# A change to a kernel

A Trainium2 kernel in Tile for eight cores. Each change is traced through the code before it is run; then its result is given, and at the end why.

## The inputs

From the reference program:

~~~python
kernel_name = 'mk_decoder_postln_d1_seqx_r8_ae8476'
~~~

The reference program's inputs, by name, type and shape, before any split over the cores:

~~~text
x: bfloat16 [16, 56, 128]
ctx_1024: bfloat16 [16, 1500, 128]
mask_1x1xSxS2_ff0: bfloat16 [1, 1, 56, 1500]
L0_attn_Wq: bfloat16 [128, 128]
L0_attn_bq: bfloat16 [128]
L0_attn_Wk: bfloat16 [128, 128]
L0_attn_bk: bfloat16 [128]
L0_attn_Wv: bfloat16 [128, 128]
L0_attn_bv: bfloat16 [128]
L0_attn_Wo: bfloat16 [128, 128]
L0_attn_bo: bfloat16 [128]
L0_attn_slopes: bfloat16 [16]
L0_xattn_Wq: bfloat16 [128, 128]
L0_xattn_bq: bfloat16 [128]
L0_xattn_Wk: bfloat16 [128, 128]
L0_xattn_bk: bfloat16 [128]
L0_xattn_Wv: bfloat16 [128, 128]
L0_xattn_bv: bfloat16 [128]
L0_xattn_Wo: bfloat16 [128, 128]
L0_xattn_bo: bfloat16 [128]
L0_ffn_shared_w1: bfloat16 [512, 128]
L0_ffn_shared_b1: bfloat16 [512]
L0_ffn_shared_w2: bfloat16 [128, 512]
L0_ffn_shared_b2: bfloat16 [128]
L0_ffn_router_w: bfloat16 [8, 128]
L0_ffn_router_b: bfloat16 [8]
L0_ffn_spec_w1: bfloat16 [8, 512, 128]
L0_ffn_spec_b1: bfloat16 [8, 512]
L0_ffn_spec_w2: bfloat16 [8, 128, 512]
L0_ffn_spec_b2: bfloat16 [8, 128]
~~~

## The kernel

This version passes the check below.

~~~python
import math
import ml_dtypes
import numpy as np
import concourse.bass as bass
import concourse.tile as tile
from concourse import mybir
BF = mybir.dt.bfloat16
F32 = mybir.dt.float32
AF = mybir.ActivationFunctionType
ALU = mybir.AluOpType
AX = mybir.AxisListType
NB = 2
Q = 56
TOK = NB * Q
D = 128
KT = 12
KP = 125
SK = 1500
NE = 8
FF = 512
REM = 12
EPS = 1e-5
GROUPS = [list(range(8))]
CORES = ("core_a", "core_b", "hbm")
def input_shard_spec():
    return {
        "x": (CORES, None, None),
        "ctx_1024": (CORES, None, None),
        "L0_ffn_spec_w1": (CORES, None, None),
        "L0_ffn_spec_w2": (CORES, None, None),
    }
def _tables():
    p = np.arange(128)
    own = ((p[:, None] % 64) // 8 == np.arange(8)[None, :]).astype(np.float32)
    kpos = np.zeros((128, 64), np.float32)
    lim = np.zeros((128, 2), np.float32)
    for base in (0, 64):
        kpos[base, :Q] = np.arange(Q) - (Q - 1)
        kpos[base + 1, :Q] = np.arange(Q)
        lim[base, 1] = 3e38
        lim[base + 1, 0] = -3e38
    m4 = ((p[:, None] % 32) // 8 == np.arange(4)[None, :]).astype(np.float32)
    eq = (p[:, None] % 64 == np.arange(Q)[None, :]).astype(np.float32)
    bt = np.concatenate([np.eye(128, dtype=np.float32), own, kpos, lim, m4, eq], axis=1)
    return bt.astype(ml_dtypes.bfloat16)
LO, HI = 1e-25, 1e20
SLOW = (3, 6, 9, 13, 16, 18)
FOLD = (2, 5, 8, 11)
COUNTS = ((2 * Q, 0, 2, SK // 2), (Q, 2, 2, 32), (128, 4, 4, 224))
def kernel(tc, ins, outs):
    nc = tc.nc
    PE, DVE, ACT, POOL, SP = nc.tensor, nc.vector, nc.scalar, nc.gpsimd, nc.sync
    ins = {k: v[tuple(slice(None) for _ in v.shape)] for k, v in ins.items()}
    out = outs[0][:, :, :]
    bt_np = _tables()
    bt_d = nc.inline_tensor(bt_np, name="bt_tab")
    NBT = bt_np.shape[1]
    with (
        tc.sbuf_pool(name="cst", bufs=1) as cst,
        tc.sbuf_pool(name="wrk", bufs=1) as wrk,
        tc.sbuf_pool(name="prob", bufs=3) as prob,
        tc.manual_schedule(),
    ):
        psA_cm = tc.psum_pool(name="psA", bufs=1)
        psA = psA_cm.__enter__()
        def bank(slot, name, dtype=F32):
            return psA.tile([128, 512] if dtype == F32 else [128, 1024], dtype, name=name, tag=f"a{slot}", bufs=1)
        bt = cst.tile([128, NBT], BF, name="bt")
        x_sb = cst.tile([TOK, D], BF, name="x_sb")
        w1 = [cst.tile([128, D], BF, name=f"w1_{i}") for i in range(4)]
        w2 = [cst.tile([128, D], BF, name=f"w2_{i}") for i in range(4)]
        ctxT = [cst.tile([128, SK], BF, name=f"ctxT{b}") for b in range(NB)]
        ctxr = cst.tile([NB * REM, D], BF, name="ctxr")
        bcol = [cst.tile([128, 1], BF, name=f"bcol{i}") for i in range(6)]
        sl = cst.tile([128, 8], BF, name="sl")
        msk = cst.tile([2 * Q, SK // 2], BF, name="msk")
        mskt = cst.tile([128, len(FOLD) * KP], BF, name="mskt")
        rtw = cst.tile([NE, D], BF, name="rtw")
        shw1 = cst.tile([128, 4, D], BF, name="shw1")
        shw2 = cst.tile([128, FF], BF, name="shw2")
        spw1 = cst.tile([128, 4, D], BF, name="spw1")
        spw2 = cst.tile([128, FF], BF, name="spw2")
        zrow = cst.tile([128, 3, D], BF, name="zrow")
        b2m = cst.tile([128, D], BF, name="b2m")
        b1r = cst.tile([128, D], BF, name="b1r")
        ones = cst.tile([128, 32], BF, name="ones")
        one0 = cst.tile([128, TOK], BF, name="one0")
        epsc = cst.tile([128, 1], F32, name="epsc")
        mhalf = cst.tile([128, 1], F32, name="mhalf")
        xT = wrk.tile([128, NB, 64], BF, name="xT")
        v1 = wrk.tile([128, 16, NB, 9], BF, name="v1")
        combp = wrk.tile([128, 128], BF, name="combp")
        warmer = cst.tile([128, 512], BF, name="warmer")
        SP.dma_start(out=x_sb[:], in_=ins["x"].rearrange("b q d -> (b q) d"))
        ACT.dma_start(out=bt[:], in_=bt_d[:, :])
        SP.dma_start(out=w1[0][:], in_=ins["L0_attn_Wq"])
        ACT.dma_start(out=w1[1][:], in_=ins["L0_attn_Wk"])
        ACT.preload_act_table_set("natural_log_exp_and_others")
        SP.dma_start(out=w1[2][:], in_=ins["L0_attn_Wv"])
        SP.dma_start(out=w2[1][:], in_=ins["L0_xattn_Wk"])
        SP.dma_start_transpose(out=ctxT[0][:, :SK - REM], in_=ins["ctx_1024"][0, :SK - REM])
        ACT.dma_start(out=w1[3][:], in_=ins["L0_attn_Wo"])
        ACT.dma_start(out=w2[2][:], in_=ins["L0_xattn_Wv"])
        SP.dma_start(out=ctxr[:], in_=ins["ctx_1024"][:, SK - REM:])
        SP.dma_start(out=w2[0][:], in_=ins["L0_xattn_Wq"])
        for h in range(2):
            SP.dma_start(out=msk[Q * h:Q * h + Q], in_=ins["mask_1x1xSxS2_ff0"][0, 0, :, SK // 2 * h:SK // 2 * (h + 1)])
        SP.dma_start(out=spw1[:], in_=ins["L0_ffn_spec_w1"][0].rearrange("(c p) d -> p c d", c=4))
        SP.dma_start(out=spw2[:], in_=ins["L0_ffn_spec_w2"][0])
        SP.dma_start_transpose(out=ctxT[1][:, :SK - REM], in_=ins["ctx_1024"][1, :SK - REM])
        SP.dma_start(out=shw1[:], in_=ins["L0_ffn_shared_w1"].rearrange("(c p) d -> p c d", c=4))
        SP.dma_start(out=shw2[:], in_=ins["L0_ffn_shared_w2"])
        SP.dma_start(out=w2[3][:], in_=ins["L0_xattn_Wo"])
        for r in range(2):
            SP.dma_start(out=mskt[64 * r:64 * r + Q].rearrange("q (t k) -> q t k", k=KP),
                         in_=ins["mask_1x1xSxS2_ff0"][0, 0].rearrange("q (t s k) -> q t s k", s=3, k=KP)[:, :, 2])
        def bias_col(i, n):
            POOL.dma_start(out=bcol[i][:], in_=ins[n].unsqueeze(1))
        for r in range(2):
            POOL.dma_start(out=sl[64 * r:64 * r + 64, :],
                           in_=ins["L0_attn_slopes"][8 * r:8 * r + 8].unsqueeze(0).to_broadcast([64, 8]))
        bias_col(0, "L0_attn_bq")
        bias_col(1, "L0_attn_bk")
        bias_col(2, "L0_attn_bv")
        bias_col(3, "L0_xattn_bk")
        DVE.memset(zrow[:], 0.0)
        POOL.dma_start(out=zrow[0:1, 0], in_=ins["L0_attn_bo"].unsqueeze(0))
        slr = cst.tile([128, 8, Q], BF, name="slr")
        lim = bt[:, 200:202]
        POOL.tensor_scalar(out=slr[:], in0=sl[:].unsqueeze(2).to_broadcast([128, 8, Q]), scalar1=lim[:, 0:1],
                           scalar2=lim[:, 1:2], op0=ALU.max, op1=ALU.min)
        bias_col(4, "L0_xattn_bq")
        bias_col(5, "L0_xattn_bv")
        DVE.memset(xT[:], 0.0)
        DVE.memset(v1[:], 0.0)
        for b in range(NB):
            DVE.memset(v1[64 * b:64 * b + Q, :, b, 8:9], 1.0)
        DVE.memset(epsc[:], EPS)
        DVE.memset(one0[:], 0.0)
        DVE.memset(one0[0:1, :], 1.0)
        DVE.memset(b1r[:], 0.0)
        DVE.memset(b2m[:], 0.0)
        DVE.memset(combp[:], 0.0)
        DVE.memset(combp[:, 8:9], 1.0)
        DVE.memset(ones[:], 1.0)
        DVE.memset(mhalf[:], -0.5)
        DVE.memset(warmer[:], 0.0)
        POOL.dma_start(out=zrow[0:1, 1], in_=ins["L0_xattn_bo"].unsqueeze(0))
        POOL.dma_start(out=b2m[0:8], in_=ins["L0_ffn_spec_b2"])
        POOL.dma_start(out=b2m[8:9], in_=ins["L0_ffn_shared_b2"].unsqueeze(0))
        POOL.dma_start(out=zrow[0:1, 2, :NE], in_=ins["L0_ffn_router_b"].unsqueeze(0))
        POOL.dma_start(out=rtw[:], in_=ins["L0_ffn_router_w"])
        POOL.dma_start(out=b1r[0:4], in_=ins["L0_ffn_shared_b1"].rearrange("(c p) -> c p", c=4))
        POOL.dma_start(out=b1r[4:36], in_=ins["L0_ffn_spec_b1"].rearrange("e (c p) -> (e c) p", c=4))
        o = 0
        ident = bt[:, o:o + 128]; o += 128
        own8 = bt[:, o:o + 8]; o += 8
        kpos = bt[:, o:o + 64]; o += 64
        lim = bt[:, o:o + 2]; o += 2
        m4 = bt[:, o:o + 4]; o += 4
        eq = bt[:, o:o + Q]; o += Q
        bv2 = cst.tile([128, TOK], BF, name="bv2")
        POOL.tensor_copy(out=bv2[:], in_=bcol[5][:].to_broadcast([128, TOK]))
        eqr = cst.tile([128, 8, Q], BF, name="eqr")
        POOL.tensor_copy(out=eqr[:], in_=eq.unsqueeze(1).to_broadcast([128, 8, Q]))
        cnt = wrk.tile([128, 8], F32, name="cnt")
        want = wrk.tile([128, 8], F32, name="want")
        raw = wrk.tile([2 * Q, 2], F32, name="raw")
        junk = wrk.tile([128, SK // 2], BF, name="junk")
        POOL.memset(cnt[:], 0.0)
        POOL.memset(want[:], 0.0)
        for p, c, n, v in COUNTS:
            POOL.memset(want[:p, c:c + n], float(v))
        band = cst.tile([128, 36, TOK], BF, name="band")
        for e in range(9):
            POOL.tensor_copy(out=band[:, 4 * e:4 * e + 4],
                             in_=ident[:, 4 * e:4 * e + 4].unsqueeze(2).to_broadcast([128, 4, TOK]))
        def ln_stats(r, name):
            st = wrk.tile([TOK, 6], F32, name=name + "_st")
            mv = wrk.tile([TOK, 2], F32, name=name + "_mv")
            DVE.bn_stats(out=st[:], in_=r)
            DVE.bn_aggr(out=mv[:], in_=st[:])
            return mv
        def rstd_act(mv, name):
            rs = wrk.tile([TOK, 1], F32, name=name + "_rs")
            lv = wrk.tile([TOK, 1], F32, name=name + "_lv")
            ACT.activation(out=lv[:], in_=mv[:, 1:2], func=AF.Ln, bias=epsc[:TOK, 0:1])
            ACT.activation(out=rs[:], in_=lv[:], func=AF.Exp, scale=-0.5)
            return rs
        def normalise(mv, rs, r, o):
            DVE.tensor_scalar(out=o, in0=r, scalar1=mv[:, 0:1], scalar2=rs[:, 0:1], op0=ALU.subtract, op1=ALU.mult)
        def w_T(slot, w, name, evict):
            pt = bank(slot, name + "_p", BF)
            PE.transpose(pt[:, :D], w[:], ident)
            t = cst.tile([128, D], BF, name=name)
            evict(t[:], pt[:, :D])
            return t[:]
        def by_dve(o, i):
            DVE.tensor_copy(out=o, in_=i)
        def by_act(o, i):
            ACT.activation(out=o, in_=i, func=AF.Copy)
        def q_scale(qps, bias, name):
            qs = wrk.tile([128, TOK], BF, name=name + "_s")
            DVE.tensor_scalar(out=qs[:], in0=qps, scalar1=bias, scalar2=1.0 / math.sqrt(8.0), op0=ALU.add, op1=ALU.mult)
            return qs
        def q_block(qs, b, name):
            t = wrk.tile([128, 8, Q], BF, name=f"{name}_{b}")
            DVE.tensor_tensor(out=t[:], in0=qs[:, Q * b:Q * b + Q].unsqueeze(1).to_broadcast([128, 8, Q]),
                              in1=own[:], op=ALU.mult)
            return t
        def warm(slot, n, w=128):
            scratch = bank(slot, "scratch")
            for _ in range(n):
                PE.matmul(scratch[:, :w], ident, warmer[:, :w], start=True, stop=True)
        own = cst.tile([128, 8, Q], BF, name="own")
        k2 = [cst.tile([128, SK], BF, name=f"k2_{b}") for b in range(NB)]
        v2 = [cst.tile([KP, KT, D], BF, name=f"v2_{b}") for b in range(NB)]
        def keys(slot, b, h, evict):
            t = bank(slot, f"pk2_{b}{h}")
            PE.matmul(t[:, :500], wk2T, ctxT[b][:, 500 * h:500 * h + 500], start=True, stop=True)
            if evict == "act":
                ACT.activation(out=k2[b][:, 500 * h:500 * h + 500], in_=t[:, :500], func=AF.Identity, bias=bcol[3][:, 0:1])
            else:
                DVE.tensor_scalar(out=k2[b][:, 500 * h:500 * h + 500], in0=t[:, :500], scalar1=bcol[3][:, 0:1],
                                  scalar2=None, op0=ALU.add)
        def values_mm(b, h, t):
            for i in range(4):
                k = 4 * h + i
                PE.matmul(t[:KP, 128 * i:128 * i + 128], ctxT[b][:, KP * k:KP * k + KP], wv2T, start=True, stop=True)
        def values_out(b, h, t):
            DVE.tensor_copy(out=v2[b][:, 4 * h:4 * h + 4].rearrange("p t d -> p (t d)"), in_=t[:KP, :])
        px = bank(0, "px", BF)
        PE.transpose(px[:, :TOK], x_sb[:], ident[:TOK, :TOK])
        DVE.tensor_copy(out=xT[:, :, :Q], in_=px[:, :TOK].rearrange("p (b q) -> p b q", b=NB))
        wqT = w_T(1, w1[0], "wqT", by_dve)
        DVE.tensor_copy(out=own[:], in_=own8.unsqueeze(2).to_broadcast([128, 8, Q]))
        wkT = w_T(2, w1[1], "wkT", by_act)
        xTf = xT[:].rearrange("p b q -> p (b q)")
        pq = bank(4, "pq")
        PE.matmul(pq[:, :128], wqT, xTf, start=True, stop=True)
        pk = bank(5, "pk")
        PE.matmul(pk[:, :128], wkT, xTf, start=True, stop=True)
        kT = wrk.tile([128, NB, 64], BF, name="kT")
        qs1 = wrk.tile([128, NB, Q], BF, name="qs1")
        DVE.tensor_scalar(out=qs1[:], in0=pq[:, :128].rearrange("p (b q) -> p b q", b=NB)[:, :, :Q], scalar1=bcol[0][:, 0:1],
                          scalar2=1.0 / math.sqrt(8.0), op0=ALU.add, op1=ALU.mult)
        ACT.activation(out=kT[:].rearrange("p b q -> p (b q)"), in_=pk[:, :128], func=AF.Identity, bias=bcol[1][:, 0:1])
        qs1f = qs1[:].rearrange("p b q -> p (b q)")
        qb1 = [q_block(qs1f, b, "qb1") for b in range(NB)]
        wvT = w_T(3, w1[2], "wvT", by_act)
        s1 = [bank(6 + r, f"s1_{r}") for r in range(2)]
        def self_scores(b):
            for r in range(2):
                PE.matmul(s1[r][64 * b:64 * b + 64, :448], kT[64 * r:64 * r + 64, b],
                          qb1[b][64 * r:64 * r + 64].rearrange("p h q -> p (h q)"), start=True, stop=False)
        self_scores(0)
        pv = bank(0, "pv")
        PE.matmul(pv[:, :D], xTf, wvT, start=True, stop=True)
        self_scores(1)
        for r in range(2):
            for b in range(NB):
                PE.matmul(s1[r][64 * b:64 * b + 64, :448], kpos[64 * r:64 * r + 64, :],
                          slr[64 * r:64 * r + 64].rearrange("p h q -> p (h q)"), start=False, stop=True)
        for b in range(NB):
            DVE.tensor_copy(out=v1[64 * b:64 * b + Q, :, b, 0:8], in_=pv[64 * b:64 * b + Q, :D].rearrange("p (h d) -> p h d", d=8))
        p1 = wrk.tile([128, 2, 8, Q], BF, name="p1")
        for r in range(2):
            ACT.activation(out=p1[:, r].rearrange("p h q -> p (h q)"), in_=s1[r][:, :448], func=AF.Exp)
        wk2T = w_T(1, w2[1], "wk2T", by_dve)
        woT = w_T(2, w1[3], "woT", by_dve)
        prx = bank(3, "prx", BF)
        PE.transpose(prx[:, :NB * REM], ctxr[:], ident[:NB * REM, :NB * REM])
        for b in range(NB):
            DVE.tensor_copy(out=ctxT[b][:, SK - REM:], in_=prx[:, REM * b:REM * b + REM])
        wv2T = w_T(4, w2[2], "wv2T", by_dve)
        wq2T = w_T(0, w2[0], "wq2T", by_dve)
        pn = bank(5, "pn")
        for r in range(2):
            for h in range(8):
                e = 8 * r + h
                PE.matmul(pn[:Q, 18 * e:18 * e + 18], p1[:, r, h], v1[:, e].rearrange("p b n -> p (b n)"), start=True, stop=True)
        pn4 = pn[:Q, :288].rearrange("p (h b n) -> p h b n", h=16, b=NB)
        rd1 = wrk.tile([Q, 16, NB], F32, name="rd1")
        DVE.reciprocal(out=rd1[:], in_=pn4[:, :, :, 8])
        on1 = wrk.tile([Q, NB, 16, 8], BF, name="on1")
        DVE.tensor_tensor(out=on1[:].rearrange("p b h d -> p h b d"), in0=pn4[:, :, :, 0:8],
                          in1=rd1[:].unsqueeze(3).to_broadcast([Q, 16, NB, 8]), op=ALU.mult)
        keys(6, 0, 0, "act")
        keys(7, 0, 1, "act")
        pot = bank(2, "pot", BF)
        for b in range(NB):
            PE.transpose(pot[:, Q * b:Q * b + Q], on1[:, b].rearrange("p h d -> p (h d)"), ident[:Q, :Q])
        oT = wrk.tile([128, TOK], BF, name="oT")
        DVE.tensor_scalar(out=oT[:], in0=pot[:, :TOK], scalar1=bcol[2][:, 0:1], scalar2=None, op0=ALU.add)
        po1 = bank(3, "po1")
        PE.matmul(po1[:TOK, :D], ident[:TOK, :TOK], x_sb[:], start=True, stop=False)
        PE.matmul(po1[:TOK, :D], one0[:], zrow[:, 0], start=False, stop=False)
        keys(1, 0, 2, "act")
        PE.matmul(po1[:TOK, :D], oT[:], woT, start=False, stop=True)
        mv1 = ln_stats(po1[:TOK, :D], "ln1")
        rs1 = rstd_act(mv1, "ln1")
        r1 = wrk.tile([TOK, D], F32, name="r1")
        DVE.tensor_copy(out=r1[:], in_=po1[:TOK, :D])
        pm = bank(4, "pm", BF)
        for t in range(KT // 2):
            PE.transpose(pm[:KP, 128 * t:128 * t + 2 * Q], msk[:, KP * t:KP * t + KP], ident[:2 * Q, :2 * Q])
        em = cst.tile([KP, 2, KT // 2, Q], BF, name="em")
        ACT.activation(out=em[:].rearrange("p a t q -> p t a q"),
                       in_=pm[:KP, :768].rearrange("p (t c) -> p t c", t=KT // 2)[:, :, :2 * Q].rearrange("p t (a q) -> p t a q", a=2),
                       func=AF.Exp)
        em = em[:].rearrange("p a t q -> p (a t) q")
        x1b = wrk.tile([TOK, D], BF, name="x1b")
        normalise(mv1, rs1, r1[:], x1b[:])
        tv = [bank(h, f"pv2_{h}") for h in range(2)]
        values_mm(0, 0, tv[0])
        values_mm(0, 1, tv[1])
        px1 = bank(3, "px1", BF)
        PE.transpose(px1[:, :TOK], x1b[:], ident[:TOK, :TOK])
        x1T = wrk.tile([128, TOK], BF, name="x1T")
        DVE.tensor_copy(out=x1T[:], in_=px1[:, :TOK])
        keys(5, 1, 0, "act")
        pq2 = bank(2, "pq2")
        PE.matmul(pq2[:, :TOK], wq2T, x1T[:], start=True, stop=True)
        qs2 = q_scale(pq2[:, :TOK], bcol[4][:, 0:1], "qb2")
        qb2 = [q_block(qs2, 0, "qb2")]
        mskc = cst.tile([128, len(FOLD) * KP], BF, name="mskc")
        for r in range(2):
            DVE.tensor_scalar(out=mskc[64 * r:64 * r + Q], in0=mskt[64 * r:64 * r + Q], scalar1=-3e38, scalar2=None, op0=ALU.max)
        keys(4, 1, 1, "act")
        warm(6, 4, 448)
        for h in range(2):
            values_out(0, h, tv[h])
        psA_cm.__exit__(None, None, None)
        class Hidden:
            def __init__(self, sfx, reuse):
                self.sfx, self.tiles = sfx, {}
                self.cm = tc.psum_pool(name="psH" + sfx, bufs=1, reuse_waits=reuse)
                self.pool = self.cm.__enter__()
            def bias(self, e):
                self.tiles[e] = self.bank(f"ph{e}")
                PE.matmul(self.tiles[e][:, :448], b1r[:], band[:, 4 * e:4 * e + 4].rearrange("p c t -> p (c t)"),
                          start=True, stop=False, skip_group_check=True)
            def bank(self, name):
                return self.pool.tile([128, 512], F32, name=name + self.sfx, tag="h", bufs=6)
            def close(self):
                self.cm.__exit__(None, None, None)
        def finish(r2, mv2, sfx, fast, hid, smalls):
            rs2 = rstd_act(mv2, "ln2" + sfx)
            ACT.preload_act_table(AF.Gelu_apprx_tanh)
            hp = hid.tiles
            def small(name, dtype=F32):
                return smalls.tile([128, 512] if dtype == F32 else [128, 1024], dtype, name=name, tag="sm", bufs=2)
            def weights(e):
                return sh_w[:] if e == 0 else all_w[:, e - 1]
            hg = {}
            accs2 = [wrk.tile([TOK, D], F32, name=f"acc{i}" + sfx) for i in range(2)]
            def expert_h(e):
                for c in range(4):
                    PE.matmul(hp[e][:, TOK * c:TOK * c + TOK], weights(e)[:, 128 * c:128 * c + 128], x2T[:, 0],
                              start=False, stop=(c == 3), skip_group_check=True)
                hg[e] = wrk.tile([128, 4, TOK], BF, name=f"hg{e}" + sfx)
                ACT.activation(out=hg[e][:].rearrange("p c t -> p (c t)"), in_=hp[e][:, :448], func=AF.Gelu_apprx_tanh)
            def expert_y(e):
                py = small(f"py{e}" + sfx) if e < 4 else hid.bank(f"py{e}")
                ys = py[:TOK, :D]
                for c in range(4):
                    PE.matmul(ys, hg[e][:, c], weights(e)[:, FF + 128 * c:FF + 128 * c + 128],
                              start=(c == 0), stop=(c == 3 and e > 0))
                if e == 0:
                    PE.matmul(ys, combT[:], b2m[:], start=False, stop=True)
                    DVE.tensor_tensor(out=accs2[1][:], in0=ys, in1=accs2[1][:], op=ALU.add)
                elif e == 2:
                    DVE.tensor_scalar(out=accs2[1][:], in0=ys, scalar1=comb[:, 1:2], scalar2=None, op0=ALU.mult)
                else:
                    if e == 8:
                        DVE.tensor_tensor(out=accs2[0][:], in0=accs2[0][:], in1=accs2[1][:], op=ALU.add)
                    a = accs2[0 if e in (1, 3, 4, 6, 8) else 1]
                    DVE.scalar_tensor_tensor(out=accm[:] if e == 8 else a[:], in0=ys, scalar=comb[:, e - 1:e],
                                             in1=x2[:] if e == 1 else a[:], op0=ALU.mult, op1=ALU.add)
            x2b = wrk.tile([TOK, D], BF, name="x2b" + sfx)
            normalise(mv2, rs2, r2, x2b[:])
            x2 = wrk.tile([TOK, D], F32, name="x2" + sfx)
            POOL.tensor_scalar(out=x2[:], in0=r2, scalar1=mv2[:, 0:1], scalar2=rs2[:, 0:1], op0=ALU.subtract, op1=ALU.mult)
            x2l = wrk.tile([TOK, D], BF, name="x2l" + sfx)
            POOL.tensor_tensor(out=x2l[:], in0=x2[:], in1=x2b[:], op=ALU.subtract)
            px2 = small("px2", BF)
            PE.transpose(px2[:, :TOK], x2b[:], ident[:TOK, :TOK])
            if fast:
                DVE.tensor_reduce(out=total[:], in_=pflag[0:1, :8], axis=AX.X, op=ALU.add)
                DVE.tensor_copy(out=flag[:], in_=total[:])
            x2T = wrk.tile([128, 2, TOK], BF, name="x2T" + sfx)
            DVE.tensor_copy(out=x2T[:, 0], in_=px2[:, :TOK])
            if fast:
                load_flag(DVE, POOL)
            expert_h(0)
            if fast:
                cc.wait_inc(recv_w, late["inc_w"], acquire=[all_w[:]])
            expert_h(1)
            px3 = small("px3", BF)
            PE.transpose(px3[:, :TOK], x2l[:], ident[:TOK, :TOK])
            DVE.tensor_copy(out=x2T[:, 1], in_=px3[:, :TOK])
            expert_h(2)
            plg = small("plg")
            PE.matmul(plg[:TOK, :NE], one0[:], zrow[:, 2, :NE], start=True, stop=False)
            for i in range(2):
                PE.matmul(plg[:TOK, :NE], x2T[:, i], rtT, start=False, stop=(i == 1))
            expert_h(3)
            lg = wrk.tile([TOK, NE], F32, name="lg" + sfx)
            DVE.tensor_copy(out=lg[:], in_=plg[:TOK, :NE])
            top = wrk.tile([TOK, 8], F32, name="top" + sfx)
            DVE.max(out=top[:], in_=lg[:])
            hm = wrk.tile([TOK, 1], F32, name="hm" + sfx)
            DVE.tensor_scalar(out=hm[:], in0=top[:, 0:1], scalar1=top[:, 1:2], scalar2=-0.5, op0=ALU.add, op1=ALU.mult)
            th = wrk.tile([TOK, NE], F32, name="th" + sfx)
            ACT.activation(out=th[:], in_=lg[:], func=AF.Tanh, bias=hm[:, 0:1])
            DVE.memset(top[:, 2:8], 3e38)
            rep = wrk.tile([TOK, NE], F32, name="rep" + sfx)
            DVE.match_replace(out=rep[:], in_to_replace=top[:], in_values=lg[:], imm_value=3e38)
            selm = wrk.tile([TOK, NE], F32, name="selm" + sfx)
            DVE.tensor_scalar(out=selm[:], in0=rep[:], scalar1=3e38, scalar2=0.5, op0=ALU.is_equal, op1=ALU.mult)
            comb = wrk.tile([TOK, NE], F32, name="comb" + sfx)
            DVE.scalar_tensor_tensor(out=comb[:], in0=th[:], scalar=1.0, in1=selm[:], op0=ALU.add, op1=ALU.mult)
            DVE.tensor_copy(out=combp[:TOK, 0:NE], in_=comb[:])
            for e in range(4, 6):
                expert_h(e)
            hid.bias(6)
            expert_h(6)
            expert_y(1)
            hid.bias(7)
            expert_h(7)
            expert_y(2)
            pct = small("pct" + sfx, BF)
            PE.transpose(pct[:, :TOK], combp[:TOK], ident[:TOK, :TOK])
            combT = wrk.tile([128, TOK], BF, name="combT" + sfx)
            DVE.tensor_copy(out=combT[:], in_=pct[:, :TOK])
            hid.bias(8)
            expert_h(8)
            expert_y(3)
            expert_y(0)
            for e in range(4, 9):
                expert_y(e)
            if fast:
                ACT.preload_act_table_set("natural_log_exp_and_others")
                load_flag(ACT, PE, SP)
            st3 = wrk.tile([TOK, 6], F32, name="st3" + sfx)
            DVE.bn_stats(out=st3[:], in_=accm[:])
            DVE.bn_aggr(out=mv3[:], in_=st3[:])
            ACT.activation(out=lv3[:], in_=mv3[:, 1:2], func=AF.Ln, bias=epsc[:TOK, 0:1])
            ACT.activation(out=rs3[:], in_=lv3[:], func=AF.Exp, scale=-0.5)
            hid.close()
        def project(po, xb, xl, un, ready):
            PE.matmul(po[:TOK, :D], one0[:], zrow[:, 1], start=True, stop=False)
            PE.matmul(po[:TOK, :D], bv2[:], wo2T, start=False, stop=False)
            for t in (xb, xl):
                PE.matmul(po[:TOK, :D], ident[:TOK, :TOK], t[:], start=False, stop=False)
            ready()
            for j in range(4):
                PE.matmul(po[:TOK, :D], un[:, j].rearrange("p b q -> p (b q)"), w2m[:, j], start=False, stop=(j == 3))
        psM_cm = tc.psum_pool(name="psM", bufs=1, reuse_waits="tile")
        psM = psM_cm.__enter__()
        psS_cm = tc.psum_pool(name="psS", bufs=1, reuse_waits="tile")
        psS = psS_cm.__enter__()
        un2 = wrk.tile([128, 4, NB, Q], BF, name="un2")
        NS = NB * KT
        probs, accs = {}, {}
        def scores(i):
            b, t = i // KT, i % KT
            s2 = psS.tile([128, 2, 512], F32, name=f"s2_{i}", tag="sc", bufs=3)
            for r in range(2):
                if t in FOLD:
                    f = FOLD.index(t)
                    PE.matmul(s2[:KP, r, :448], mskc[64 * r:64 * r + Q, KP * f:KP * f + KP],
                              eqr[64 * r:64 * r + Q].rearrange("p h q -> p (h q)"), start=True, stop=False)
            for r in range(2):
                PE.matmul(s2[:KP, r, :448], k2[b][64 * r:64 * r + 64, KP * t:KP * t + KP],
                          qb2[b][64 * r:64 * r + 64].rearrange("p h q -> p (h q)"), start=t not in FOLD, stop=True)
            p2 = prob.tile([KP, 2, 448], BF, name="p2", bufs=6)
            ACT.activation(out=p2[:], in_=s2[:KP, :, :448], func=AF.Exp)
            probs[i] = p2
        def masked(i):
            t = i % KT
            if t in FOLD:
                return
            p3 = prob.tile([KP, 2, 448], BF, name="p3", bufs=7)
            eng = POOL if i in SLOW else DVE
            eng.tensor_tensor(out=p3[:].rearrange("p r (h q) -> p (r h) q", q=Q),
                              in0=probs[i][:].rearrange("p r (h q) -> p (r h) q", q=Q),
                              in1=em[:, t].unsqueeze(1).to_broadcast([KP, 16, Q]), op=ALU.mult)
            probs[i] = p3
        done = {0: 0, 1: 0}
        def pv_tile(i):
            b, t = i // KT, i % KT
            if done[b] == 0:
                accs[b] = psM.tile([128, 512], F32, name=f"a2_{b}", tag="sm", bufs=2)
            acc, p = accs[b], probs.pop(i)
            for k in range(2):
                for g in range(4):
                    cs = slice((g % 2) * 224, (g % 2) * 224 + 224)
                    lhs = v2[b][:, t, 32 * g:32 * g + 32] if k == 0 else ones[:KP, :32]
                    PE.matmul(acc[32 * g:32 * g + 32, 224 * k:224 * k + 224], lhs, p[:, g // 2, cs],
                              start=(done[b] == 0 and k == 0), stop=(done[b] == KT - 1), skip_group_check=True)
            done[b] += 1
        own_w = cst.tile([128, 2 * FF], BF, name="own_w")
        sh_w = cst.tile([128, 2 * FF], BF, name="sh_w")
        all_w = cst.tile([128, NE, 2 * FF], BF, name="all_w")
        ally = wrk.tile([TOK, 8, D], BF, name="ally")
        yb = wrk.tile([TOK, D], BF, name="yb")
        accm = wrk.tile([TOK, D], F32, name="accm")
        mv3 = wrk.tile([TOK, 2], F32, name="mv3")
        rs3 = wrk.tile([TOK, 1], F32, name="rs3")
        lv3 = wrk.tile([TOK, 1], F32, name="lv3")
        DVE.tensor_copy(out=all_w[0:1, 0, 0:1], in_=ctxT[0][0:1, 0:1])
        DVE.tensor_copy(out=all_w[0:1, 0, 0:1], in_=ctxT[1][0:1, 0:1])
        cc_cm = tc.collective(replica_groups=GROUPS, shared_outs=[all_w[:], ally[:]], sems=2)
        cc = cc_cm.__enter__()
        recv_w, recv_y = cc.sems
        late = {}
        def spare(name, dtype=F32):
            return psM.tile([128, 512] if dtype == F32 else [128, 1024], dtype, name=name, tag="sm", bufs=2)
        def expert_T(a, c2, dst, nm):
            pt = spare("pt_" + nm, BF)
            for c in range(4):
                PE.transpose(pt[:, 128 * c:128 * c + 128], a[:, c], ident)
                PE.transpose(pt[:, FF + 128 * c:FF + 128 * c + 128], c2[:, 128 * c:128 * c + 128], ident)
            DVE.tensor_copy(out=dst[:], in_=pt[:])
        def late_values(b, h):
            t = spare(f"pvl_{b}{h}")
            values_mm(b, h, t)
            values_out(b, h, t)
        def late_keys(b, h):
            t = spare(f"pkl_{b}{h}")
            PE.matmul(t[:, :500], wk2T, ctxT[b][:, 500 * h:500 * h + 500], start=True, stop=True)
            DVE.tensor_scalar(out=k2[b][:, 500 * h:500 * h + 500], in0=t[:, :500], scalar1=bcol[3][:, 0:1],
                              scalar2=None, op0=ALU.add)
        def small_weights():
            pt = spare("pt_w", BF)
            PE.transpose(pt[:, :NE], rtw[:], ident[:NE, :NE])
            PE.transpose(pt[:, 128:256], w2[3][:], ident)
            late["w"] = t = cst.tile([128, 256], BF, name="rt_wo2")
            DVE.tensor_copy(out=t[:, :NE], in_=pt[:, :NE])
            DVE.tensor_copy(out=t[:, 128:], in_=pt[:, 128:256])
            m4f = cst.tile([128, 4], F32, name="m4f")
            DVE.tensor_copy(out=m4f[:], in_=m4)
            late["wm"] = w2m = cst.tile([128, 4, D], BF, name="w2m")
            for j in range(4):
                POOL.tensor_scalar(out=w2m[:, j], in0=t[:, 128:], scalar1=m4f[:, j:j + 1], scalar2=1.0,
                                   op0=ALU.mult, op1=ALU.mult)
        def count(eng, x, v, op, o):
            p, w = x.shape
            eng.tensor_scalar(out=junk[:p, :w], in0=x, scalar1=v, scalar2=None, op0=op, op1=ALU.add, accum_out=o)
        def check_mask(i):
            v, op, o = ((20.0, ALU.is_le, cnt[:2 * Q, 0:1]), (-40.0, ALU.is_ge, raw[:, 0:1]),
                        (-1000.0, ALU.is_le, raw[:, 1:2]))[i]
            count(DVE, msk[:], v, op, o)
            if i == 2:
                POOL.tensor_tensor(out=cnt[:2 * Q, 1:2], in0=raw[:, 0:1], in1=raw[:, 1:2], op=ALU.add)
        def check_rows(eng, c, rd):
            p = rd.shape[0]
            count(eng, rd, HI, ALU.is_le, cnt[:p, c:c + 1])
            count(eng, rd, LO, ALU.is_ge, cnt[:p, c + 1:c + 2])
        off = wrk.tile([128, 8], BF, name="off")
        flag = wrk.tile([1, 1], mybir.dt.int32, name="flag")
        total = wrk.tile([1, 1], F32, name="total")
        def after(i):
            if i == 0:
                late_values(0, 2)
            elif i == 1:
                late_keys(1, 2)
            elif i == 6:
                expert_T(spw1, spw2, own_w, "sp")
                late["inc_w"] = cc.remote_dma_broadcast_einops(all_w[:], own_w[:], remote_sem=recv_w,
                                                               repeat="R p f -> S p R f")
            elif i == 4:
                qb2.append(q_block(qs2, 1, "qb2"))
            elif i in (5, 7, 9):
                late_values(1, (i - 5) // 2)
            elif i == 11:
                small_weights()
            elif i == 12:
                expert_T(shw1, shw2, sh_w, "sh")
            elif i == 17:
                late["x1"] = x1 = wrk.tile([TOK, D], F32, name="x1")
                POOL.tensor_scalar(out=x1[:], in0=r1[:], scalar1=mv1[:, 0:1], scalar2=rs1[:, 0:1],
                                   op0=ALU.subtract, op1=ALU.mult)
                late["x1l"] = x1l = wrk.tile([TOK, D], BF, name="x1l")
                POOL.tensor_tensor(out=x1l[:], in0=x1[:], in1=x1b[:], op=ALU.subtract)
                check_rows(DVE, 2, rd1[:].rearrange("p h b -> p (h b)"))
                check_mask(2)
            elif i in (8, 14):
                check_mask(int(i == 14))
            elif i == 20:
                check_rows(DVE, 4, rd2[0][:])
        rd2 = [wrk.tile([128, 224], F32, name=f"rd2_{b}") for b in range(NB)]
        def scale_rows(b):
            DVE.tensor_tensor(out=un2[:, :, b], in0=accs[b][:, 0:224].rearrange("p (j q) -> p j q", j=4),
                              in1=rd2[b][:].rearrange("p (j q) -> p j q", j=4), op=ALU.mult)
        waiting = []
        scores(0)
        scores(1)
        scores(2)
        for i in range(NS):
            if 0 < i and i + 2 < NS:
                scores(i + 2)
            after(i)
            masked(i)
            waiting.append(i)
            if i % 2 == 1:
                for j in [j for j in waiting if j + (5 if j in SLOW else 2) <= i]:
                    pv_tile(j)
                    waiting.remove(j)
            if 16 <= i < 20:
                c = i - 16
                DVE.reciprocal(out=rd2[0][:, 56 * c:56 * c + 56], in_=accs[0][:, 224 + 56 * c:224 + 56 * c + 56])
                if i == 19:
                    scale_rows(0)
        psS_cm.__exit__(None, None, None)
        hid = Hidden("", "tile")
        assert waiting == [NS - 2, NS - 1], waiting
        pv_tile(NS - 2)
        pv_tile(NS - 1)
        for e in range(3):
            hid.bias(e)
        ld2 = wrk.tile([128, 224], F32, name="ld2")
        ACT.activation(out=ld2[:], in_=accs[1][:, 224:448], func=AF.Ln)
        ACT.activation(out=rd2[1][:], in_=ld2[:], func=AF.Exp, scale=-1.0)
        po2 = psM.tile([128, 512], F32, name="po2", tag="sm", bufs=2)
        wo2T, rtT, w2m = late["w"][:, 128:], late["w"][:, :NE], late["wm"]
        project(po2, x1b, late["x1l"], un2, lambda: scale_rows(1))
        check_rows(DVE, 6, rd2[1][:])
        for e in range(3, 6):
            hid.bias(e)
        scratch = psM.tile([128, 512], F32, name="scratch2", tag="sm", bufs=2)
        for _ in range(2):
            PE.matmul(scratch[:, :448], ident, warmer[:, :448], start=True, stop=True)
        mv2 = ln_stats(po2[:TOK, :D], "ln2")
        r2 = wrk.tile([TOK, D], F32, name="r2")
        DVE.tensor_copy(out=r2[:], in_=po2[:TOK, :D])
        DVE.tensor_tensor(out=off[:], in0=cnt[:], in1=want[:], op=ALU.not_equal)
        pflag = psM.tile([128, 512], F32, name="pflag", tag="sm", bufs=2)
        PE.matmul(pflag[:32, :8], ones[:, :32], off[:], start=True, stop=True)
        def with_maximum():
            psB_cm = tc.psum_pool(name="psB", bufs=8)
            psB = psB_cm.__enter__()
            def pb(name, dtype=F32):
                return psB.tile([128, 512] if dtype == F32 else [128, 1024], dtype, name=name, tag="b", bufs=8)
            mskf = wrk.tile([128, SK], BF, name="mskf")
            identf = wrk.tile([128, 128], F32, name="identf")
            DVE.tensor_copy(out=identf[:], in_=ident)
            rows = wrk.tile([128, 128], BF, name="rows")
            DVE.memset(rows[:], 0.0)
            shift = wrk.tile([128, NB, 896], BF, name="shift")
            DVE.memset(shift[:], 0.0)
            for r in range(2):
                DVE.memset(rows[64 * r:64 * r + 3], 1.0)
                SP.dma_start(out=mskf[64 * r:64 * r + Q], in_=ins["mask_1x1xSxS2_ff0"][0, 0])
                DVE.tensor_scalar(out=mskf[64 * r:64 * r + Q], in0=mskf[64 * r:64 * r + Q], scalar1=-3e38,
                                  scalar2=None, op0=ALU.max)
            def set_shift(mx, p, parts, nm):
                pt = [pb(f"pt{nm}{i}") for i in range(2)]
                for j in range(7):
                    PE.transpose(pt[j // 4][:, 128 * (j % 4):128 * (j % 4) + p], mx[:, 128 * j:128 * j + 128], identf[:p, :p])
                for b, (lo, hi) in parts.items():
                    m7 = wrk.tile([128, 7], F32, name=f"m7{nm}{b}")
                    for i, n in ((0, 4), (1, 3)):
                        DVE.tensor_reduce(out=m7[:, 4 * i:4 * i + n], axis=AX.X, op=ALU.max,
                                          in_=pt[i][:, :].rearrange("p (j k) -> p j k", k=128)[:, :n, lo:hi])
                    DVE.tensor_scalar(out=m7[:], in0=m7[:], scalar1=-1.0, scalar2=None, op0=ALU.mult)
                    pieces = wrk.tile([128, 3, 7], BF, name=f"pieces{nm}{b}")
                    for i in range(3):
                        DVE.tensor_copy(out=pieces[:, i], in_=m7[:])
                        if i < 2:
                            DVE.tensor_tensor(out=m7[:], in0=m7[:], in1=pieces[:, i], op=ALU.subtract)
                    pr = pb(f"pr{nm}{b}", BF)
                    PE.transpose(pr[:21, :128], pieces[:].rearrange("p i j -> p (i j)"), ident)
                    flat = wrk.tile([21, 128], BF, name=f"flat{nm}{b}")
                    DVE.tensor_copy(out=flat[:], in_=pr[:21, :128])
                    hop = nc.dram_tensor(f"hop_{nm}{b}", [3, 896], BF)
                    SP.dma_start(out=hop[:, :].rearrange("i (j k) -> (i j) k", j=7), in_=flat[:])
                    for r in range(2):
                        SP.dma_start(out=shift[64 * r:64 * r + 3, b], in_=hop[:, :])
            def self_f(name, last):
                s = [pb(f"{name}{r}") for r in range(2)]
                for r in range(2):
                    for b in range(NB):
                        PE.matmul(s[r][64 * b:64 * b + 64, :448], kT[64 * r:64 * r + 64, b],
                                  qb1[b][64 * r:64 * r + 64].rearrange("p h q -> p (h q)"), start=True, stop=False)
                        PE.matmul(s[r][64 * b:64 * b + 64, :448], kpos[64 * r:64 * r + 64, :],
                                  slr[64 * r:64 * r + 64].rearrange("p h q -> p (h q)"), start=False, stop=not last)
                        if last:
                            PE.matmul(s[r][64 * b:64 * b + 64, :448], rows[64 * r:64 * r + 64, :64],
                                      shift[64 * r:64 * r + 64, b, 448 * r:448 * r + 448], start=False, stop=True)
                return s
            s = self_f("sa", False)
            mxs = wrk.tile([128, 2, 448], F32, name="mxs")
            for r in range(2):
                DVE.tensor_copy(out=mxs[:, r], in_=s[r][:, :448])
            set_shift(mxs[:].rearrange("p r c -> p (r c)"), 128, {b: (64 * b, 64 * b + Q) for b in range(NB)}, "s")
            s = self_f("sb", True)
            pf = wrk.tile([128, 2, 8, Q], BF, name="pf")
            for r in range(2):
                ACT.activation(out=pf[:, r].rearrange("p h q -> p (h q)"), in_=s[r][:, :448], func=AF.Exp)
            pn = pb("pnf")
            for e in range(16):
                PE.matmul(pn[:Q, 18 * e:18 * e + 18], pf[:, e // 8, e % 8], v1[:, e].rearrange("p b n -> p (b n)"),
                          start=True, stop=True)
            pn4 = pn[:Q, :288].rearrange("p (h b n) -> p h b n", h=16, b=NB)
            rdf = wrk.tile([Q, 16, NB], F32, name="rdf")
            DVE.reciprocal(out=rdf[:], in_=pn4[:, :, :, 8])
            onf = wrk.tile([Q, NB, 16, 8], BF, name="onf")
            DVE.tensor_tensor(out=onf[:].rearrange("p b h d -> p h b d"), in0=pn4[:, :, :, 0:8],
                              in1=rdf[:].unsqueeze(3).to_broadcast([Q, 16, NB, 8]), op=ALU.mult)
            pot = pb("potf", BF)
            for b in range(NB):
                PE.transpose(pot[:, Q * b:Q * b + Q], onf[:, b].rearrange("p h d -> p (h d)"), ident[:Q, :Q])
            oTf = wrk.tile([128, TOK], BF, name="oTf")
            DVE.tensor_scalar(out=oTf[:], in0=pot[:, :TOK], scalar1=bcol[2][:, 0:1], scalar2=None, op0=ALU.add)
            po = pb("pof")
            PE.matmul(po[:TOK, :D], ident[:TOK, :TOK], x_sb[:], start=True, stop=False)
            PE.matmul(po[:TOK, :D], one0[:], zrow[:, 0], start=False, stop=False)
            PE.matmul(po[:TOK, :D], oTf[:], woT, start=False, stop=True)
            mv = ln_stats(po[:TOK, :D], "ln1f")
            rs = rstd_act(mv, "ln1f")
            xb, xl = (wrk.tile([TOK, D], BF, name=n) for n in ("x1bf", "x1lf"))
            xf = wrk.tile([TOK, D], F32, name="x1f")
            normalise(mv, rs, po[:TOK, :D], xb[:])
            normalise(mv, rs, po[:TOK, :D], xf[:])
            DVE.tensor_tensor(out=xl[:], in0=xf[:], in1=xb[:], op=ALU.subtract)
            pxf = pb("pxf", BF)
            PE.transpose(pxf[:, :TOK], xb[:], ident[:TOK, :TOK])
            xTf = wrk.tile([128, TOK], BF, name="xTf")
            DVE.tensor_copy(out=xTf[:], in_=pxf[:, :TOK])
            pqf = pb("pqf")
            PE.matmul(pqf[:, :TOK], wq2T, xTf[:], start=True, stop=True)
            qsf = q_scale(pqf[:, :TOK], bcol[4][:, 0:1], "qf")
            qbf = [q_block(qsf, b, "qbf") for b in range(NB)]
            unf = wrk.tile([128, 4, NB, Q], BF, name="unf")
            def cross_f(b, t, r, last):
                s = pb(f"sc{b}{t}{r}{last}")
                PE.matmul(s[:KP, :448], k2[b][64 * r:64 * r + 64, KP * t:KP * t + KP],
                          qbf[b][64 * r:64 * r + 64].rearrange("p h q -> p (h q)"), start=True, stop=False)
                PE.matmul(s[:KP, :448], mskf[64 * r:64 * r + Q, KP * t:KP * t + KP],
                          eqr[64 * r:64 * r + Q].rearrange("p h q -> p (h q)"), start=False, stop=not last)
                if last:
                    PE.matmul(s[:KP, :448], rows[64 * r:64 * r + 64, :KP],
                              shift[64 * r:64 * r + 64, b, 448 * r:448 * r + 448], start=False, stop=True)
                return s
            for b in range(NB):
                mx = wrk.tile([KP, 2, 448], F32, name=f"mx{b}")
                for t in range(KT):
                    for r in range(2):
                        s = cross_f(b, t, r, False)
                        if t == 0:
                            DVE.tensor_copy(out=mx[:, r], in_=s[:KP, :448])
                        else:
                            DVE.tensor_tensor(out=mx[:, r], in0=s[:KP, :448], in1=mx[:, r], op=ALU.max)
                set_shift(mx[:].rearrange("p r c -> p (r c)"), KP, {b: (0, KP)}, "c")
                acc = pb(f"accf{b}")
                for t in range(KT):
                    pc = prob.tile([KP, 2, 448], BF, name="pcf", bufs=2)
                    for r in range(2):
                        s = cross_f(b, t, r, True)
                        ACT.activation(out=pc[:, r], in_=s[:KP, :448], func=AF.Exp)
                    for i in range(2):
                        for g in range(4):
                            cs = slice((g % 2) * 224, (g % 2) * 224 + 224)
                            lhs = v2[b][:, t, 32 * g:32 * g + 32] if i == 0 else ones[:KP, :32]
                            PE.matmul(acc[32 * g:32 * g + 32, 224 * i:224 * i + 224], lhs, pc[:, g // 2, cs],
                                      start=(t == 0 and i == 0), stop=(t == KT - 1), skip_group_check=True)
                rdc = wrk.tile([128, 224], F32, name=f"rdc{b}")
                DVE.reciprocal(out=rdc[:], in_=acc[:, 224:448])
                DVE.tensor_tensor(out=unf[:, :, b], in0=acc[:, 0:224].rearrange("p (j q) -> p j q", j=4),
                                  in1=rdc[:].rearrange("p (j q) -> p j q", j=4), op=ALU.mult)
            po2f = pb("po2f")
            project(po2f, xb, xl, unf, lambda: None)
            r2f = wrk.tile([TOK, D], F32, name="r2f")
            DVE.tensor_copy(out=r2f[:], in_=po2f[:TOK, :D])
            psB_cm.__exit__(None, None, None)
            psL_cm = tc.psum_pool(name="psL", bufs=1)
            psL = psL_cm.__enter__()
            hid_f = Hidden("_f", "pool")
            for e in range(6):
                hid_f.bias(e)
            finish(r2f[:], ln_stats(r2f[:], "ln2f"), "_f", False, hid_f, psL)
            psL_cm.__exit__(None, None, None)
        regs = nc.alloc_registers("bad")
        def load_flag(*engines):
            for e in engines:
                e.reg_load(regs[e.engine], flag[0:1, 0:1])
        finish(r2[:], mv2, "", True, hid, psM)
        psM_cm.__exit__(None, None, None)
        bad = nc.snap(regs, donate=True, min_val=0, max_val=1024)
        with tc.If(bad > 0):
            with_maximum()
        normalise(mv3, rs3, accm[:], yb[:])
        inc_y = cc.remote_dma_broadcast_einops(ally[:], yb[:], remote_sem=recv_y, repeat="R p f -> S p R f")
        cc.wait_inc(recv_y, inc_y, acquire=[ally[:]])
        cc_cm.__exit__(None, None, None)
        SP.dma_start(out=out.rearrange("b q d -> (b q) d").rearrange("(r t) d -> t r d", r=8), in_=ally[:])
~~~

## The check

Each version is built for the chip and then run in the instruction-level simulator with its race detector on. The run must end, and the outputs must be finite and agree with the reference within bounds. A version can fail by a data race, a semaphore race, a deadlock, NaN or inf, wrong values, a read of memory that it has not written, or a refusal by the build. The simulator fills memory that was never written with NaN and refuses most reads of bytes that still belong to an earlier tile. Tile gives a tile its slot at its first write; tiles of one tag take their slots in the order in which the code first writes them, while other ready work may be reordered; a deadlock over slots is found when the kernel is built.

## Change 1, to the kernel above

~~~diff
--- before.py
+++ after.py
@@ -361,7 +361,7 @@
                 hg[e] = wrk.tile([128, 4, TOK], BF, name=f"hg{e}" + sfx)
                 ACT.activation(out=hg[e][:].rearrange("p c t -> p (c t)"), in_=hp[e][:, :448], func=AF.Gelu_apprx_tanh)
             def expert_y(e):
-                py = small(f"py{e}" + sfx) if e < 4 else hid.bank(f"py{e}")
+                py = small(f"py{e}" + sfx) if e in (1, 2) else hid.bank(f"py{e}")
                 ys = py[:TOK, :D]
                 for c in range(4):
                     PE.matmul(ys, hg[e][:, c], weights(e)[:, FF + 128 * c:FF + 128 * c + 128],
@@ -374,7 +374,7 @@
                 else:
                     if e == 8:
                         DVE.tensor_tensor(out=accs2[0][:], in0=accs2[0][:], in1=accs2[1][:], op=ALU.add)
-                    a = accs2[0 if e in (1, 3, 4, 6, 8) else 1]
+                    a = accs2[0 if e in (1, 3, 5, 6, 8) else 1]
                     DVE.scalar_tensor_tensor(out=accm[:] if e == 8 else a[:], in0=ys, scalar=comb[:, e - 1:e],
                                              in1=x2[:] if e == 1 else a[:], op0=ALU.mult, op1=ALU.add)
             x2b = wrk.tile([TOK, D], BF, name="x2b" + sfx)
@@ -426,18 +426,16 @@
             hid.bias(6)
             expert_h(6)
             expert_y(1)
+            expert_y(2)
             hid.bias(7)
             expert_h(7)
-            expert_y(2)
             pct = small("pct" + sfx, BF)
             PE.transpose(pct[:, :TOK], combp[:TOK], ident[:TOK, :TOK])
             combT = wrk.tile([128, TOK], BF, name="combT" + sfx)
             DVE.tensor_copy(out=combT[:], in_=pct[:, :TOK])
             hid.bias(8)
             expert_h(8)
-            expert_y(3)
-            expert_y(0)
-            for e in range(4, 9):
+            for e in (3, 4, 5, 0, 6, 7, 8):
                 expert_y(e)
             if fast:
                 ACT.preload_act_table_set("natural_log_exp_and_others")
@@ -561,35 +559,33 @@
         off = wrk.tile([128, 8], BF, name="off")
         flag = wrk.tile([1, 1], mybir.dt.int32, name="flag")
         total = wrk.tile([1, 1], F32, name="total")
-        def after(i):
-            if i == 0:
-                late_values(0, 2)
-            elif i == 1:
-                late_keys(1, 2)
-            elif i == 6:
-                expert_T(spw1, spw2, own_w, "sp")
-                late["inc_w"] = cc.remote_dma_broadcast_einops(all_w[:], own_w[:], remote_sem=recv_w,
-                                                               repeat="R p f -> S p R f")
-            elif i == 4:
-                qb2.append(q_block(qs2, 1, "qb2"))
-            elif i in (5, 7, 9):
-                late_values(1, (i - 5) // 2)
-            elif i == 11:
-                small_weights()
-            elif i == 12:
-                expert_T(shw1, shw2, sh_w, "sh")
-            elif i == 17:
-                late["x1"] = x1 = wrk.tile([TOK, D], F32, name="x1")
-                POOL.tensor_scalar(out=x1[:], in0=r1[:], scalar1=mv1[:, 0:1], scalar2=rs1[:, 0:1],
-                                   op0=ALU.subtract, op1=ALU.mult)
-                late["x1l"] = x1l = wrk.tile([TOK, D], BF, name="x1l")
-                POOL.tensor_tensor(out=x1l[:], in0=x1[:], in1=x1b[:], op=ALU.subtract)
-                check_rows(DVE, 2, rd1[:].rearrange("p h b -> p (h b)"))
-                check_mask(2)
-            elif i in (8, 14):
-                check_mask(int(i == 14))
-            elif i == 20:
-                check_rows(DVE, 4, rd2[0][:])
+        def share():
+            expert_T(spw1, spw2, own_w, "sp")
+            late["inc_w"] = cc.remote_dma_broadcast_einops(all_w[:], own_w[:], remote_sem=recv_w,
+                                                           repeat="R p f -> S p R f")
+        def residual():
+            x1 = wrk.tile([TOK, D], F32, name="x1")
+            POOL.tensor_scalar(out=x1[:], in0=r1[:], scalar1=mv1[:, 0:1], scalar2=rs1[:, 0:1],
+                               op0=ALU.subtract, op1=ALU.mult)
+            late["x1l"] = x1l = wrk.tile([TOK, D], BF, name="x1l")
+            POOL.tensor_tensor(out=x1l[:], in0=x1[:], in1=x1b[:], op=ALU.subtract)
+        def inverse(c):
+            DVE.reciprocal(out=rd2[0][:, 56 * c:56 * c + 56], in_=accs[0][:, 224 + 56 * c:224 + 56 * c + 56])
+        beside = {
+            2: [lambda: late_keys(1, 2)],
+            3: [share],
+            5: [lambda: late_values(0, 2)],
+            6: [lambda: qb2.append(q_block(qs2, 1, "qb2")), lambda: check_mask(1)],
+            8: [lambda: late_values(1, 0), lambda: check_mask(0)],
+            9: [lambda: expert_T(shw1, shw2, sh_w, "sh")],
+            11: [lambda: late_values(1, 1)],
+            13: [lambda: late_values(1, 2)],
+            14: [small_weights, lambda: check_mask(2)],
+            16: [lambda: inverse(0)],
+            17: [residual, lambda: check_rows(DVE, 2, rd1[:].rearrange("p h b -> p (h b)")), lambda: inverse(1)],
+            18: [lambda: inverse(2)],
+            20: [lambda: inverse(3), lambda: scale_rows(0)],
+        }
         rd2 = [wrk.tile([128, 224], F32, name=f"rd2_{b}") for b in range(NB)]
         def scale_rows(b):
             DVE.tensor_tensor(out=un2[:, :, b], in0=accs[b][:, 0:224].rearrange("p (j q) -> p j q", j=4),
@@ -601,18 +597,14 @@
         for i in range(NS):
             if 0 < i and i + 2 < NS:
                 scores(i + 2)
-            after(i)
+            for f in beside.get(i, ()):
+                f()
             masked(i)
             waiting.append(i)
             if i % 2 == 1:
                 for j in [j for j in waiting if j + (5 if j in SLOW else 2) <= i]:
                     pv_tile(j)
                     waiting.remove(j)
-            if 16 <= i < 20:
-                c = i - 16
-                DVE.reciprocal(out=rd2[0][:, 56 * c:56 * c + 56], in_=accs[0][:, 224 + 56 * c:224 + 56 * c + 56])
-                if i == 19:
-                    scale_rows(0)
         psS_cm.__exit__(None, None, None)
         hid = Hidden("", "tile")
         assert waiting == [NS - 2, NS - 1], waiting
@@ -620,6 +612,7 @@
         pv_tile(NS - 1)
         for e in range(3):
             hid.bias(e)
+        check_rows(DVE, 4, rd2[0][:])
         ld2 = wrk.tile([128, 224], F32, name="ld2")
         ACT.activation(out=ld2[:], in_=accs[1][:, 224:448], func=AF.Ln)
         ACT.activation(out=rd2[1][:], in_=ld2[:], func=AF.Exp, scale=-1.0)
~~~

### Trace

1. The hunks, in order.
   - `expert_y`: only `py1` and `py2` stay in tag `sm` (two banks); `py0` and `py3` join tag `h` (six banks).
   - Accumulator choice: index 0 for e in (1, 3, 5, 6, 8); experts 4 and 5 swap chains.
   - Tail of `finish`: `expert_y(2)` precedes `hid.bias(7)`; the last loop runs 3, 4, 5, 0, 6, 7, 8.
   - `after(i)` becomes the table `beside`. Work on `spare` banks, `k2`, `v2`, `qb2`, `own_w`, `sh_w`, `raw`, `cnt`, `rd2[0]` and `un2` changes iteration. `late["x1"]` goes.
   - The loop end loses its reciprocals, which become `inverse(c)` at 16, 17, 18, 20, with `scale_rows(0)` at 20.
   - `check_rows(DVE, 4, rd2[0][:])` moves behind the first three `hid.bias` calls.

2. Tag `h` by hand. `ph0` to `ph5` fill six slots. `ph6`, `ph7` and `ph8` follow `ph0`, `ph1` and `ph2`, whose last reader is the Gelu ACTIVATE of each. Then `py3`, `py4`, `py5` follow `ph3`, `ph4`, `ph5`; `py0`, `py6`, `py7` follow `ph6`, `ph7`, `ph8`; `py8` follows `py3`. Does `py8` wait on something later than itself? The only reader of `py3` is the expert 3 instruction on DVE, emitted five experts earlier, and it needs `comb` and `accs2[0]`, both earlier still. Every Gelu up to 8 is also emitted before `expert_y(3)`. No wait points forward.

3. Stale contents in those banks: each `py` starts with `start=(c == 0)`. The Trainium skill's PSUM page says such a matmul clears the written bits of the whole bank over the quadrants written and overwrites its output, so old hidden sums are not added. For e=0 the fourth matmul has `stop` false and the `combT` matmul closes the group. It writes the same columns 0 to 127 and adds.

4. Tag `sm` in `finish`: `scratch2`, `pflag`, `px2`, `px3`, `plg`, `py1`, `py2`, `pct`. `py1` needs `px3` free, by the `x2T[:, 1]` copy. `py2` needs `plg` free, by the `lg` copy. `pct` needs `py1` free, by the expert 1 instruction on DVE. All three readers are emitted before the new tile. `expert_y(2)` reads `hg[2]`, from `expert_h(2)`, long before. Its early place only removes a wait from `pct`'s predecessors. The fallback call uses `psL` with the same two slots and the same sequence, and `hid_f` with its six; two plus six is eight banks.

5. Arithmetic of the chains. Chain 0: e=1 writes `accs2[0]` from `x2`, then 3, 5, 6 add. Chain 1: e=2 writes `accs2[1]` with a plain multiply, then 4 adds, then 0 adds through `tensor_tensor`, then 7 adds. At e=8 the chains are summed into `accs2[0]`, and the last instruction writes `accm`. Is any expert dropped, or any accumulator read before its first write? Nine experts 1, 2, 3, 4, 5, 0, 6, 7, 8 each occur once; the first read of `accs2[1]` is at 4, after 2. The `combT` operand is copied before the loop. Only float32 summation order differs.

6. The table's names: `inverse` reads `rd2` and a lambda calls `scale_rows`, both bound after `beside` is built. They are closure variables read when called, and the loop runs after both are bound. `small_weights` and `share` are defined above the dictionary. `late["x1"]` has no other reader; `project` receives `late["x1l"]`, which `residual` sets at 17.

7. Tag `sm` in the main loop. First trips: i=2 writes `pkl_12`; i=3 writes `pt_sp`; at the end of i=3, items 0 and 1 qualify (0+2, 1+2 ≤ 3), so `a2_0` comes third and waits on the `k2[1]` eviction of `pkl_12`. Then one slot serves `pvl_02` (5), `pvl_10` (8), `pt_sh` (9), `pvl_11` (11), `pvl_12` (13), `pt_w` (14). Each is evacuated by DVE inside its own call. `a2_1` appears at i=15, when 12 qualifies, after `pt_w`. So does any spare fall while both accumulators are live? The last spare is at 14, one trip before. Placing `small_weights` at 15 would also have preceded the pv work; at 16 it would not have fitted.

8. When is `a2_0` finished? At i=13, 10 and 11 run; 9 is in `SLOW` and needs 14 ≤ i, so it runs at 15 as the twelfth, with `stop`. `inverse(0)` is at 16, so all columns are final. Columns 0–55, 56–111, 112–167 and 168–223 of `rd2[0]` are written at 16, 17, 18, 20, and `scale_rows(0)` follows `inverse(3)` in the list for 20. `po2`, which takes this slot, is written after the loop, so its wait looks backward.

9. Late operands against first reads.
   - `v2[0]` tiles 8 to 11: written at 5; `pv_tile(8)` runs at 11.
   - `k2[1]` columns 1000 to 1499: written at 2; `scores(20)` is called at 18.
   - `qb2[1]`: appended at 6; `scores(12)` is called at 10.
   - `v2[1]` tiles 0 to 3 at 8, first read by `pv_tile(12)` at 15; tiles 4 to 7 at 11, first read by 16 at 19; tiles 8 to 11 at 13, read from 20 on.
   - `sh_w` at 9 and the `late["w"]`, `late["wm"]` tiles at 14 precede `project` and `finish`.
   None is late.

10. The share at i=3. `expert_T` reads `spw1` and `spw2`, loaded by SP DMAs; Tile makes the transposes wait on them. PE may stall there behind `scores(5)`, but those DMAs wait on nothing in the loop. The DVE copy to `own_w` then frees `pt_sp`, and POOL's `masked(3)` comes later. Could the broadcast now meet a crossbar transpose, which the hang page of the Trainium skill warns can end in a DMA hang? The lines `DVE.tensor_copy(out=all_w[0:1, 0, 0:1], in_=ctxT[0][0:1, 0:1])` and its `ctxT[1]` twin wait for both transposes before `tc.collective` is entered with `all_w` shared. The `own_w` copy is behind them on DVE, so sending follows this core's transposes. For arrivals, the dependency of `all_w` that the peers' readiness handshake relies on is untouched. `late["inc_w"]` is set well before `cc.wait_inc`, and the count of increments is the same.

11. Rotation of `p2` and `p3`: `masked`, `pv_tile` and `scores` keep their places. For example `p2` number 8 is written at i=6, and number 2, a `FOLD` tile, is consumed by `pv_tile(2)` at 5. On DVE the added copy in i=3 waits on PE transposes emitted after `scores(5)`, whose `s2` bank needs only exp 2. No loop of waits forms.

12. The checks. `check_mask(1)` at 6 writes `raw[:, 0:1]`, `check_mask(0)` at 8 writes `cnt` column 0, and `check_mask(2)` at 14 writes `raw[:, 1:2]`, after which POOL adds both columns into `cnt` column 1. Neither `raw` column is read unwritten. `rd2[0]` is checked after 20 and before `off` is formed, so the six `cnt` columns match `want` as before. `junk` is written by DVE alone.

13. Weighing. No fault was found. The riskiest new access is the broadcast's source and target at i=3, closed by the two `all_w` copies from `ctxT`; next is tag `sm`, where `pt_w` at 14 ends just before `a2_1` at 15. What remains uncertain is the unseen handshake of the collective. The forecast is that the version builds, runs to the end and agrees with the reference.

Verdict before the run: it passes the check (chance of passing: 89 in 100).

### Result

The version passed the check.

## Why change 1 passed

A near version deadlocked:

~~~text
concourse.bass_interp.DeadlockException: Deadlock detected!
Tile pkl_12_716 (needed by I-717, InstMatmult from kernel.py::530) is waiting for a slot of tag 'sm' of pool 'psM' (bufs=2); all of that tag's slots are held by a2_0_469, a2_1_702.
If the tiles on a line above must be live at the same time, raise bufs= for their tag or give some of them another tag.
Core 0, ins I-718, InstTensorScalarPtr from kernel.py::531 deadlocked waiting for instruction I-717, InstMatmult from kernel.py::530 to complete in instruction I-718
Core 0, ins I-719, InstReciprocal from kernel.py::573 deadlocked waiting for instruction I-718, InstTensorScalarPtr from kernel.py::531 to start in instruction I-719
[cut]
~~~

From that version to this one:

~~~diff
--- before.py
+++ after.py
@@ -573,14 +573,14 @@
             DVE.reciprocal(out=rd2[0][:, 56 * c:56 * c + 56], in_=accs[0][:, 224 + 56 * c:224 + 56 * c + 56])
         beside = {
-            2: [share],
-            3: [lambda: check_mask(0)],
+            2: [lambda: late_keys(1, 2)],
+            3: [share],
             5: [lambda: late_values(0, 2)],
             6: [lambda: qb2.append(q_block(qs2, 1, "qb2")), lambda: check_mask(1)],
-            8: [lambda: late_values(1, 0)],
+            8: [lambda: late_values(1, 0), lambda: check_mask(0)],
             9: [lambda: expert_T(shw1, shw2, sh_w, "sh")],
             11: [lambda: late_values(1, 1)],
             13: [lambda: late_values(1, 2)],
             14: [small_weights, lambda: check_mask(2)],
-            16: [lambda: late_keys(1, 2), lambda: inverse(0)],
+            16: [lambda: inverse(0)],
             17: [residual, lambda: check_rows(DVE, 2, rd1[:].rearrange("p h b -> p (h b)")), lambda: inverse(1)],
             18: [lambda: inverse(2)],
~~~

The tight place is tag `sm` of pool `psM`, with two slots. `accs[0]` is a tile of that tag from the first `pv_tile` at i=3 until its last reader, `scale_rows(0)`, at i=20. `accs[1]` is first written at i=15, when item 12 meets `j + (5 if j in SLOW else 2) <= i`. From then until i=20 both slots are held, so no spare tile may be written. In this version `2: [lambda: late_keys(1, 2)]` writes its spare before either accumulator, and the last spare is `small_weights` at 14.

The near version had `16: [lambda: late_keys(1, 2), lambda: inverse(0)]`. Its message says `pkl_12_716` waits for a slot while `a2_0_469` and `a2_1_702` hold both. The matmul I-717 cannot start, so the `InstTensorScalarPtr` I-718 waits for it, and the `InstReciprocal` I-719 waits for I-718 to start. I-719 comes from line 573, which the diff shows as the reciprocal in `inverse`; as it comes directly behind I-718, it is `inverse(0)`. The reciprocals and `scale_rows(0)`, which must run before `a2_0` is freed, are thus behind I-718 on VectorE, which waits for the matmul that needs the slot. The holding of slots comes from the message; the order on VectorE is the written order, which `tc.manual_schedule()` without `engines=` keeps on every engine. In the kernel before the change, `late_keys(1, 2)` stood at i=1 and its last spare at 12, which protected it.

The trace in hindsight. Step 7 decided it: the last spare is at 14 and `a2_1` first appears at 15; step 8 shows when `a2_0` is done. Four details are false. Step 2, "five experts earlier": expert 3 is six places before expert 8, with five between. Step 4, "only removes a wait from `pct`'s predecessors": no wait goes, because `py2` still waits for `plg` and still precedes `pct`; only its place before `hid.bias(7)` is new. Step 9, "first read by 16 at 19": 16 is in `SLOW` and runs at 21, so the first read of those tiles is `pv_tile(17)` at 19. Step 12, "the six `cnt` columns": `off` compares eight. None changes the outcome. Step 10 rested on the collective's handshake for the peers; the pass shows no fault there in the simulator and settles nothing about the chip. Step 13 ranked the broadcast above tag `sm`, where the near version broke.

To carry over. When work that takes a spare tile is moved within a loop, list the tag's live tiles at the new trip. If long-lived tiles hold all its slots, check whether the instructions that free one come later on the queue that the moved work would block.
